# Closing columns of the Winograd-transformed planes, and the border count that the tensor and vector engines wait for, in a mixed direct/Winograd quantised 3x3 convolution

A Trainium2 kernel in raw Bass, reviewed for correctness before it was run.

## The reference

~~~python
import numpy as np
import jax
import jax.numpy as jnp
def _softmax(x, axis=-1):
    return jax.nn.softmax(x, axis=axis)
def _gelu(x):
    return jax.nn.gelu(x, approximate=True)
def _silu(x):
    return jax.nn.silu(x)
def _sigmoid(x):
    return jax.nn.sigmoid(x)
def _layernorm(x, axis=-1, eps=1e-5):
    m = jnp.mean(x, axis=axis, keepdims=True)
    v = jnp.var(x, axis=axis, keepdims=True)
    return (x - m) / jnp.sqrt(v + eps)
def _scatter_add(tgt, idx, src, axis=0):
    return tgt.at[idx].add(src)
def _segment_sum(src, seg, n):
    return jax.ops.segment_sum(src, seg, n)
kernel_name = 'mk_conv_seq_d1_conv_nchw128_1a1f66'
def setup_inputs(seed: int = 0):
    np.random.seed(seed)
    _w = jnp.asarray
    def _rec_inputs():
        import jax
        import jax.numpy as jnp
        _gk = jax.random.key(seed)
        x = -0.0003957 + 1 * jax.random.normal(jax.random.fold_in(_gk, 1), (32, 128, 56, 56), jnp.float32)
        return x
    x = _rec_inputs()
    def _L0_conv_setup():
        import jax, jax.numpy as jnp
        import numpy as np
        POOL_K = 8
        THRESH = 0.05
        EPS = 1e-05
        def _round_ste(x):
            return x + jax.lax.stop_gradient(jnp.round(x) - x)
        def _quant_act_uint(x, scale, bits):
            n = 2.0 ** bits - 1.0
            return jnp.clip(_round_ste(x / scale), 0.0, n) * scale
        def _quant_weight_per_oc(w, bits):
            n = 2.0 ** (bits - 1) - 1.0
            s = jnp.max(jnp.abs(w), axis=(1, 2, 3), keepdims=True) / n
            return jnp.clip(_round_ste(w / s), -n, n) * s
        def _conv(x, w):
            return jax.lax.conv_general_dilated(x, w, window_strides=(1, 1), padding=((1, 1), (1, 1)), dimension_numbers=('NCHW', 'OIHW', 'NCHW'))
        def _predictor_mask(x):
            B, C, H, W = x.shape
            pooled = x.reshape(B, C, H // POOL_K, POOL_K, W // POOL_K, POOL_K).mean(axis=(3, 5))
            m = pooled >= THRESH
            m = jnp.repeat(jnp.repeat(m, POOL_K, axis=2), POOL_K, axis=3)
            return jax.lax.stop_gradient(m)
        key = jax.random.key(seed)
        k1, k2, k3 = jax.random.split(key, 3)
        x = jax.random.normal(k1, (32, 128, 56, 56), jnp.float32)
        w_high = jax.random.normal(k2, (128, 128, 3, 3), jnp.float32) * 0.05
        w_low = jax.random.normal(k3, (128, 128, 3, 3), jnp.float32) * 0.05
        return {'x': x, 'w_high': w_high, 'w_low': w_low, 'act_scale_high': jnp.float32(0.02), 'act_scale_low': jnp.float32(0.04)}
    _L0_conv_all = _L0_conv_setup()
    _L0_conv_in = {k: v for k, v in _L0_conv_all.items() if k in ('w_high', 'w_low', 'act_scale_high', 'act_scale_low', )}
    del _L0_conv_all
    return {
        "x": x,
        "L0_conv_w_high": _L0_conv_in["w_high"],
        "L0_conv_w_low": _L0_conv_in["w_low"],
        "L0_conv_act_scale_high": _L0_conv_in["act_scale_high"],
        "L0_conv_act_scale_low": _L0_conv_in["act_scale_low"],
    }
def reference(x, L0_conv_w_high, L0_conv_w_low, L0_conv_act_scale_high, L0_conv_act_scale_low):
    import jax
    import jax.numpy as jnp
    def _L0_conv_ref(x, w_high, w_low, act_scale_high, act_scale_low):
        import jax, jax.numpy as jnp
        import numpy as np
        POOL_K = 8
        THRESH = 0.05
        EPS = 1e-05
        def _round_ste(x):
            return x + jax.lax.stop_gradient(jnp.round(x) - x)
        def _quant_act_uint(x, scale, bits):
            n = 2.0 ** bits - 1.0
            return jnp.clip(_round_ste(x / scale), 0.0, n) * scale
        def _quant_weight_per_oc(w, bits):
            n = 2.0 ** (bits - 1) - 1.0
            s = jnp.max(jnp.abs(w), axis=(1, 2, 3), keepdims=True) / n
            return jnp.clip(_round_ste(w / s), -n, n) * s
        def _conv(x, w):
            return jax.lax.conv_general_dilated(x, w, window_strides=(1, 1), padding=((1, 1), (1, 1)), dimension_numbers=('NCHW', 'OIHW', 'NCHW'))
        def _predictor_mask(x):
            B, C, H, W = x.shape
            pooled = x.reshape(B, C, H // POOL_K, POOL_K, W // POOL_K, POOL_K).mean(axis=(3, 5))
            m = pooled >= THRESH
            m = jnp.repeat(jnp.repeat(m, POOL_K, axis=2), POOL_K, axis=3)
            return jax.lax.stop_gradient(m)
        mask = _predictor_mask(x)
        x_high = jnp.where(mask, x, EPS)
        x_low = jnp.where(mask, EPS, x)
        y_high = _conv(_quant_act_uint(x_high, act_scale_high, 8), _quant_weight_per_oc(w_high, 8))
        y_low = _conv(_quant_act_uint(x_low, act_scale_low, 4), _quant_weight_per_oc(w_low, 4))
        return y_high + y_low
    def _gn(v, G=32, eps=1e-5):
        B_, C_, H_, W_ = v.shape
        g = v.reshape(B_, G, C_ // G, H_, W_)
        m = jnp.mean(g, axis=(2, 3, 4), keepdims=True)
        s = jnp.var(g, axis=(2, 3, 4), keepdims=True)
        return ((g - m) / jnp.sqrt(s + eps)).reshape(v.shape)
    def _ln_c(v, eps=1e-6):
        m = jnp.mean(v, axis=1, keepdims=True)
        s = jnp.var(v, axis=1, keepdims=True)
        return (v - m) / jnp.sqrt(s + eps)
    def _ln_t(v, eps=1e-5):
        m = jnp.mean(v, axis=-1, keepdims=True)
        s = jnp.var(v, axis=-1, keepdims=True)
        return (v - m) / jnp.sqrt(s + eps)
    def _to_tokens(v):
        B_, C_, H_, W_ = v.shape
        return v.reshape(B_, C_, H_ * W_).transpose(0, 2, 1)
    def _from_tokens(t, like):
        B_, C_, H_, W_ = like.shape
        return t.transpose(0, 2, 1).reshape(B_, C_, H_, W_)
    x = _L0_conv_ref(x, L0_conv_w_high, L0_conv_w_low, L0_conv_act_scale_high, L0_conv_act_scale_low)
    return x
_drawn_inputs = setup_inputs
def setup_inputs(seed=0):
    import zlib
    import numpy as np
    out = dict(_drawn_inputs(seed))
    spreads = {}
    factors = {}
    for name, (base, spread) in spreads.items():
        noise = np.random.default_rng([zlib.crc32(name.encode()), seed]).standard_normal(out[name].shape)
        drawn = base * np.exp(spread * noise) if base else spread * noise
        out[name] = jnp.asarray(drawn.astype(out[name].dtype))
    for name, factor in factors.items():
        out[name] = (out[name] * factor).astype(out[name].dtype)
    return out
~~~

## The kernel before

This version read memory that it had not written, or went out of bounds:

~~~text
RuntimeError: Attempt to read data for sbuf tensor v1_h0 (id: 23) accessed memory that's partially uninitialized
~~~

~~~python
from contextlib import ExitStack
import concourse.bass as bass
from concourse import mybir
ALU = mybir.AluOpType
ACT = mybir.ActivationFunctionType
AX = mybir.AxisListType
F32 = mybir.dt.float32
F16 = mybir.dt.float16
I16 = mybir.dt.int16
POOL = 8
THRESH = 0.05
EPS = 1e-5
TAPS = 9
BITS = {"h": (8, 8), "l": (4, 4)}
def conv_program(nc, x, w_high, w_low, scale_high, scale_low, y):
    B, C, H, W = x.shape
    OC = w_high.shape[0]
    P = 128
    assert C == P and OC == P and H == 56 and W % POOL == 0 and B % 2 == 0 and B >= 6
    BY, BX = H // POOL, W // POOL
    HW = H * W
    ROWS = POOL
    N = ROWS * W
    assert N <= 512
    PITCH = W + 2
    PLANE = (H + 2) * PITCH + 4
    PAIRS = 4
    BANDS = (("direct", 16), ("winograd", 0), ("direct", 40), ("winograd", 24), ("direct", 48))
    WINO = [row for kind, row in BANDS if kind == "winograd"]
    NW = len(WINO)
    WSTEP = (WINO[1] - WINO[0]) * PITCH
    UNITS = [(row, j) for kind, row in BANDS for j in ((None,) if kind == "direct" else range(4))]
    NU = len(UNITS)
    FIRST_STORE = 24
    FIRST_APPLY = 4
    EXTRA = 2 * 3
    MATS = TAPS + EXTRA
    xd = x.rearrange("b c h w -> b c (h w)")
    yd = y.rearrange("b c h w -> b c (h w)")
    with ExitStack() as ctx:
        def sb(name, shape, dt):
            return ctx.enter_context(nc.sbuf_tensor(name, shape, dt))
        def sem(name):
            return ctx.enter_context(nc.semaphore(name))
        psum = ctx.enter_context(nc.psum_tensor("psum", [P, 2 * PAIRS, 512], F32))
        xbuf = [sb(f"xbuf{p}", [P, HW], F32) for p in range(2)]
        ybuf = [sb(f"ybuf{p}", [P, HW], F32) for p in range(2)]
        half_sum = sb("half_sum", [P, BY, POOL // 2 * W], F32)
        rounded = {k: sb(f"rounded_{k}", [P, HW], I16) for k in "hl"}
        clipped = {k: sb(f"clipped_{k}", [P, HW], F16) for k in "hl"}
        plane = {k: [sb(f"plane_{k}{p}", [P, PLANE], F16) for p in range(2)] for k in "hl"}
        v03 = {k: [sb(f"v03_{k}{p}", [P, NW, (2 * ROWS + 1) * PITCH + 4], F16) for p in range(2)] for k in "hl"}
        v1 = {k: [sb(f"v1_{k}{p}", [P, NW, ROWS * PITCH + 4], F16) for p in range(2)] for k in "hl"}
        v2 = {k: [sb(f"v2_{k}{p}", [P, NW, ROWS * PITCH + 4], F16) for p in range(2)] for k in "hl"}
        pooled = sb("pooled", [P, BY, BX], F32)
        mask = {k: sb(f"mask_{k}", [P, BY, W], F16) for k in "hl"}
        parts = [sb(f"parts{w}", [P, 4, N], F32) for w in range(NW)]
        sums = sb("sums", [P, 2, N], F32)
        PART_AT = (0, 2, 3, 1)
        wraw = {k: sb(f"wraw_{k}", [P, C, TAPS], F32) for k in "hl"}
        wint = {k: sb(f"wint_{k}", [P, C, TAPS], I16) for k in "hl"}
        wq = {k: sb(f"wq_{k}", [P, MATS, C], F16) for k in "hl"}
        g02 = {k: sb(f"g02_{k}", [P, 3, C], F16) for k in "hl"}
        half_g1 = {k: sb(f"half_g1_{k}", [P, 3, C], F16) for k in "hl"}
        wT = {k: sb(f"wT_{k}", [P, MATS, OC], F16) for k in "hl"}
        ident = sb("ident", [P, P], F16)
        zero = sb("zero", [P, 1], F16)
        act_scale = {k: sb(f"act_scale_{k}", [P, 1], F32) for k in "hl"}
        inv_act = {k: sb(f"inv_act_{k}", [P, 1], F32) for k in "hl"}
        eps_int = {k: sb(f"eps_int_{k}", [P, 1], I16) for k in "hl"}
        q_eps = {k: sb(f"q_eps_{k}", [P, 1], F32) for k in "hl"}
        neg_q_eps = {k: sb(f"neg_q_eps_{k}", [P, 1], F32) for k in "hl"}
        w_max = {k: sb(f"w_max_{k}", [P, 1], F32) for k in "hl"}
        w_scale = {k: sb(f"w_scale_{k}", [P, 1], F32) for k in "hl"}
        w_inv = {k: sb(f"w_inv_{k}", [P, 1], F32) for k in "hl"}
        w_sum = {k: sb(f"w_sum_{k}", [P, 1], F32) for k in "hl"}
        out_scale = {k: sb(f"out_scale_{k}", [P, 1], F32) for k in "hl"}
        neg_out_scale = {k: sb(f"neg_out_scale_{k}", [P, 1], F32) for k in "hl"}
        bias_part = {k: sb(f"bias_part_{k}", [P, 1], F32) for k in "hl"}
        bias = sb("bias", [P, 1], F32)
        s_scales = sem("scales_loaded")
        s_w = {k: sem(f"w_loaded_{k}") for k in "hl"}
        s_ident = sem("ident_ready")
        s_chain = sem("setup_chain")
        s_act = sem("act_scales_ready")
        s_border = sem("borders_ready")
        s_out_scales = sem("out_scales_ready")
        s_wq = {k: sem(f"wq_ready_{k}") for k in "hl"}
        s_wt = {k: sem(f"w_transposed_{k}") for k in "hl"}
        s_wT = {k: sem(f"wT_ready_{k}") for k in "hl"}
        s_x = [sem(f"x_loaded{p}") for p in range(2)]
        s_half = sem("half_sums_ready")
        s_pooled = sem("x_pooled")
        s_mask = sem("masks_ready")
        s_round = {k: sem(f"rounded_ready_{k}") for k in "hl"}
        s_clip = {k: sem(f"clipped_ready_{k}") for k in "hl"}
        s_plane = {k: sem(f"plane_ready_{k}") for k in "hl"}
        s_v = {k: sem(f"v_ready_{k}") for k in "hl"}
        s_high = sem("high_product")
        s_low = sem("low_product")
        s_part = sem("high_scaled")
        s_both = sem("both_scaled")
        s_sums = sem("sums_ready")
        s_merged = sem("band_merged")
        s_stored = [sem(f"y_stored{p}") for p in range(2)]
        block = ctx.enter_context(nc.Block())
        def rows(buf, at, count, step=1):
            return buf[:, at:at + count * step * PITCH].rearrange("p (h s w) -> p h s w", s=step, w=PITCH)[:, :, 0, 0:W]
        def moving(k, p, row, j, t):
            if j is None:
                return rows(plane[k][p], (row + t // 3) * PITCH + 1 + t % 3, ROWS)
            w = WINO.index(row)
            if j in (1, 2):
                return rows((v1, v2)[j - 1][k][p][:, w, :], 1 + t, ROWS)
            return rows(v03[k][p][:, w, :], (j // 3) * PITCH + 1 + t, ROWS, 2)
        def stationary(k, j, t):
            if j is None:
                return wT[k][:, t, :]
            return wT[k][:, {0: 0, 1: TAPS, 2: TAPS + 3, 3: 6}[j] + t, :]
        def first_image(n):
            return isinstance(n, int) and n == 0
        def early(n):
            return isinstance(n, int) and n < 2
        def loaded(i):
            return 16 * i + 16
        def over_images(eng, body):
            body(0, 0, 2)
            body(0, 1, 2)
            with eng.Fori(1, B // 2 - 1) as i:
                body(i, 0, 2)
                body(i, 1, 2)
            body(B // 2 - 1, 0, 1)
            body(B // 2 - 1, 1, 0)
        @block.sync
        def _(sp):
            sp.dma_start(wraw["h"][:, :, :].rearrange("p c t -> p (c t)"),
                         w_high.rearrange("o c a b -> o (c a b)")).then_inc(s_w["h"], 16)
            sp.dma_start(xbuf[0][:, :], xd[0, :, :]).then_inc(s_x[0], 16)
            sp.dma_start(wraw["l"][:, :, :].rearrange("p c t -> p (c t)"),
                         w_low.rearrange("o c a b -> o (c a b)")).then_inc(s_w["l"], 16)
            sp.dma_start(xbuf[1][:, :], xd[1, :, :]).then_inc(s_x[1], 16)
            def step(i, p, after):
                n = 2 * i + p
                cut = FIRST_STORE * W
                all_units, all_bands = n * NU + NU, n * NW + NW
                if not isinstance(i, int):
                    all_units, all_bands = sp.snap(all_units), sp.snap(all_bands)
                sp.wait_ge(s_merged, n * NW + 1)
                sp.dma_start(yd[bass.ds(n, 1), :, 0:cut].rearrange("b c n -> (b c) n"),
                             ybuf[p][:, 0:cut]).then_inc(s_stored[p], 16)
                if after == 2:
                    sp.wait_ge(s_half, n + 1)
                    sp.wait_ge(s_round["l"], n + 1)
                    sp.dma_start(xbuf[p][:, :], xd[bass.ds(n + 2, 1), :, :].rearrange("b c n -> (b c) n")
                                 ).then_inc(s_x[p], 16)
                sp.wait_ge(s_merged, all_bands)
                sp.wait_ge(s_both, all_units)
                sp.dma_start(yd[bass.ds(n, 1), :, cut:HW].rearrange("b c n -> (b c) n"),
                             ybuf[p][:, cut:HW]).then_inc(s_stored[p], 16)
            with sp.Fori(0, B // 2 - 1) as i:
                step(i, 0, 2)
                step(i, 1, 2)
            step(B // 2 - 1, 0, 1)
            step(B // 2 - 1, 1, 0)
            for p in range(2):
                sp.wait_ge(s_stored[p], 32 * (B // 2))
        @block.gpsimd
        def _(pool):
            nc.gpsimd.memset(zero[:, :], 0.0).then_inc(s_ident, 1)
            nc.gpsimd.memset(ident[:, :], 0.0).then_inc(s_ident, 1)
            pool.wait_ge(s_ident, 2)
            nc.gpsimd.affine_select(out=ident[:, :], in_=ident[:, :], compare_op=ALU.not_equal, fill=1.0,
                                    base=0, pattern=[[-1, P]], channel_multiplier=1).then_inc(s_ident, 1)
            pool.wait_ge(s_act, 1)
            for k in "hl":
                for p in range(2):
                    top = plane[k][p][:, 0:PITCH + 2]
                    sides = plane[k][p][:, 2 * PITCH:(H + 1) * PITCH].rearrange("p (h w) -> p h w", w=PITCH)[:, :, 0:2]
                    bottom = plane[k][p][:, (H + 1) * PITCH:PLANE]
                    for part in (top, sides, bottom):
                        shape = list(part.shape)
                        src = zero[:, :].to_broadcast(shape) if len(shape) == 2 else \
                            zero[:, :].unsqueeze(2).to_broadcast(shape)
                        nc.gpsimd.tensor_scalar(part, src, neg_q_eps[k][:, 0:1], None, ALU.add
                                                ).then_inc(s_border, 1)
            def half_sums(i, p):
                n = 2 * i + p
                pool.wait_ge(s_x[p], loaded(i))
                if not first_image(n):
                    pool.wait_ge(s_pooled, n)
                halves = xbuf[p][:, :].rearrange("p (a y w) -> p a y w", a=BY, y=2)
                nc.gpsimd.tensor_tensor(half_sum[:, :, :], halves[:, :, 0, :], halves[:, :, 1, :], ALU.add
                                        ).then_inc(s_half, 1)
            def merge(n, p, w):
                last_unit = UNITS.index((WINO[w], 3))
                part = parts[w]
                pool.wait_ge(s_both, n * NU + last_unit + 1)
                for e, op in enumerate((ALU.add, ALU.subtract)):
                    nc.gpsimd.tensor_tensor(sums[:, e, :], part[:, PART_AT[1], :], part[:, PART_AT[2], :], op
                                            ).then_inc(s_sums, 1)
                pool.wait_ge(s_sums, 2 * (n * NW + w + 1))
                out = ybuf[p][:, WINO[w] * W:(WINO[w] + 2 * ROWS) * W]
                nc.gpsimd.tensor_tensor(out.rearrange("p (h e w) -> p e h w", e=2, w=W),
                                        part[:, 0:2, :].rearrange("p e (h w) -> p e h w", w=W),
                                        sums[:, :, :].rearrange("p e (h w) -> p e h w", w=W), ALU.add
                                        ).then_inc(s_merged, 1)
            half_sums(0, 0)
            half_sums(0, 1)
            def body(i, p, after):
                n = 2 * i + p
                if not early(n):
                    pool.wait_ge(s_stored[p], 32 * i)
                merge(n, p, 0)
                if after == 2:
                    half_sums(i + 1, p)
                merge(n, p, 1)
            over_images(pool, body)
        @block.tensor
        def _(pe):
            pe.wait_ge(s_ident, 3)
            for n, k in enumerate("hl"):
                pe.wait_ge(s_wq[k], 4)
                for t in range(MATS):
                    bank = psum[:, 2 * n + t // 8, :].bitcast(F16)
                    last = nc.tensor.transpose(bank[:, (t % 8) * OC:(t % 8 + 1) * OC], wq[k][:, t, :], ident[:, :])
                    if t == 7 or t == MATS - 1:
                        last.then_inc(s_wt[k], 1)
            for k in "hl":
                pe.wait_ge(s_wT[k], 2)
            pe.wait_ge(s_border, 12)
            def body(i, p, _):
                n = 2 * i + p
                for u, (row, j) in enumerate(UNITS):
                    pair = u % PAIRS
                    back = PAIRS if u >= PAIRS else NU - max(c for c in range(NU) if c % PAIRS == pair) + u
                    if u >= PAIRS or not first_image(n):
                        pe.wait_ge(s_both, n * NU + u - back + 1)
                    for k, done in (("h", s_high), ("l", s_low)):
                        if u == 0:
                            pe.wait_ge(s_plane[k], 2 * n + 2)
                        if j == 0 and row == WINO[0]:
                            pe.wait_ge(s_v[k], 3 * n + 3)
                        count = TAPS if j is None else 3
                        for t in range(count):
                            last = nc.tensor.matmul(psum[:, 2 * pair + (k == "l"), 0:N], stationary(k, j, t),
                                                    moving(k, p, row, j, t), start=(t == 0), stop=(t == count - 1))
                        last.then_inc(done, 1)
            over_images(pe, body)
        @block.scalar
        def _(act):
            for k, s in (("h", scale_high), ("l", scale_low)):
                act.dma_start(act_scale[k][:, :], s.to_broadcast([P, 1])).then_inc(s_scales, 16)
            def quantise(k, i, p):
                act.wait_ge(s_x[p], loaded(i))
                n = 2 * i + p
                if not first_image(n):
                    act.wait_ge(s_clip[k], n)
                nc.scalar.activation(rounded[k][:, :], xbuf[p][:, :], ACT.Relu,
                                     scale=inv_act[k][:, 0:1]).then_inc(s_round[k], 1)
            act.wait_ge(s_act, 1)
            quantise("h", 0, 0)
            quantise("l", 0, 0)
            for n, k in enumerate("hl"):
                for m, (t0, t1) in enumerate(((0, 8), (8, MATS))):
                    act.wait_ge(s_wt[k], m + 1)
                    bank = psum[:, 2 * n + m, :].bitcast(F16)
                    nc.scalar.copy(wT[k][:, t0:t1, :], bank[:, 0:(t1 - t0) * OC].rearrange("p (t o) -> p t o", o=OC)
                                   ).then_inc(s_wT[k], 1)
            act.wait_ge(s_out_scales, 1)
            def body(i, p, after):
                n = 2 * i + p
                for u, (row, j) in enumerate(UNITS):
                    if after and u == 0:
                        quantise("h", i + p, 1 - p)
                    if after and u == 5:
                        quantise("l", i + p, 1 - p)
                    if u == 0 and not early(n):
                        act.wait_ge(s_stored[p], 32 * i)
                    if j == 0 and not first_image(n):
                        act.wait_ge(s_merged, (n - 1) * NW + WINO.index(row) + 1)
                    dst = ybuf[p][:, row * W:row * W + N] if j is None else parts[WINO.index(row)][:, PART_AT[j], :]
                    act.wait_ge(s_high, n * NU + u + 1)
                    nc.scalar.activation(dst, psum[:, 2 * (u % PAIRS), 0:N], ACT.Identity,
                                         bias=0.0 if j in (1, 2) else bias[:, 0:1],
                                         scale=(neg_out_scale if j == 3 else out_scale)["h"][:, 0:1]
                                         ).then_inc(s_part, 1)
            over_images(act, body)
        @block.vector
        def _(dve):
            chain = [0]
            def link(ins):
                chain[0] += 1
                ins.then_inc(s_chain, 1)
                dve.wait_ge(s_chain, chain[0])
            dve.wait_ge(s_scales, 32)
            for k in "hl":
                top = 2.0 ** BITS[k][0] - 1.0
                link(nc.vector.reciprocal(inv_act[k][:, :], act_scale[k][:, :]))
                link(nc.vector.tensor_scalar(eps_int[k][:, :], inv_act[k][:, :], EPS, 0.0, ALU.mult, ALU.max))
                link(nc.vector.tensor_scalar(q_eps[k][:, :], eps_int[k][:, :], top, None, ALU.min))
                last = nc.vector.tensor_scalar(neg_q_eps[k][:, :], q_eps[k][:, :], -1.0, None, ALU.mult)
                if k == "h":
                    link(last)
                else:
                    last.then_inc(s_act, 1)
            def quantise_weights(k):
                top = 2.0 ** (BITS[k][1] - 1) - 1.0
                dve.wait_ge(s_w[k], 16)
                link(nc.vector.tensor_reduce(w_max[k][:, :], wraw[k][:, :, :].rearrange("p c t -> p (c t)"), AX.X,
                                             ALU.max, apply_absolute_value=True))
                link(nc.vector.tensor_scalar(w_scale[k][:, :], w_max[k][:, :], 1.0 / top, None, ALU.mult))
                link(nc.vector.reciprocal(w_inv[k][:, :], w_scale[k][:, :]))
                link(nc.vector.tensor_scalar(wint[k][:, :, :], wraw[k][:, :, :], w_inv[k][:, 0:1], None, ALU.mult))
                nc.vector.tensor_scalar(wq[k][:, 0:TAPS, :].rearrange("p t c -> p c t"), wint[k][:, :, :], top, -top,
                                        ALU.min, ALU.max).then_inc(s_wq[k], 1)
                dve.wait_ge(s_wq[k], 1)
                nc.vector.tensor_tensor(g02[k][:, :, :], wq[k][:, 0:3, :], wq[k][:, 6:9, :], ALU.add
                                        ).then_inc(s_chain, 1)
                chain[0] += 1
                link(nc.vector.tensor_scalar(half_g1[k][:, :, :], wq[k][:, 3:6, :], 0.5, None, ALU.mult))
                for m, op in enumerate((ALU.add, ALU.subtract)):
                    at = TAPS + 3 * m
                    nc.vector.scalar_tensor_tensor(wq[k][:, at:at + 3, :], g02[k][:, :, :], 0.5, half_g1[k][:, :, :],
                                                   ALU.mult, op).then_inc(s_wq[k], 1)
                link(nc.vector.tensor_reduce(w_sum[k][:, :], wq[k][:, 0:TAPS, :].rearrange("p t c -> p (t c)"), AX.X,
                                             ALU.add))
                link(nc.vector.tensor_tensor(out_scale[k][:, :], w_scale[k][:, :], act_scale[k][:, :], ALU.mult))
                link(nc.vector.tensor_scalar(neg_out_scale[k][:, :], out_scale[k][:, :], -1.0, None, ALU.mult))
                link(nc.vector.tensor_tensor(bias_part[k][:, :], w_sum[k][:, :], q_eps[k][:, :], ALU.mult))
                nc.vector.tensor_tensor(bias_part[k][:, :], bias_part[k][:, :], out_scale[k][:, :], ALU.mult
                                        ).then_inc(s_wq[k], 1)
            def pool_image(n):
                dve.wait_ge(s_half, n + 1)
                nc.vector.tensor_reduce(pooled[:, :, :],
                                        half_sum[:, :, :].rearrange("p a (y b x) -> p a b y x", b=BX, x=POOL),
                                        AX.XY, ALU.add).then_inc(s_pooled, 1)
            def masks(n):
                dve.wait_ge(s_pooled, n + 1)
                for k, op in (("h", ALU.is_ge), ("l", ALU.is_lt)):
                    nc.vector.tensor_scalar(
                        mask[k][:, :, :].rearrange("p a (b x) -> p (a b) x", x=POOL),
                        pooled[:, :, :].rearrange("p a b -> p (a b)").unsqueeze(2).to_broadcast([P, BY * BX, POOL]),
                        1.0 / POOL ** 2, THRESH, ALU.mult, op).then_inc(s_mask, 1)
            def clip(k, n):
                dve.wait_ge(s_round[k], n + 1)
                nc.vector.tensor_scalar(clipped[k][:, :], rounded[k][:, :], 2.0 ** BITS[k][0] - 1.0,
                                        q_eps[k][:, 0:1], ALU.min, ALU.subtract).then_inc(s_clip[k], 1)
            def apply_mask(k, n, p, part):
                a0, a1 = ((0, FIRST_APPLY), (FIRST_APPLY, BY))[part]
                if part == 0:
                    dve.wait_ge(s_clip[k], n + 1)
                    dve.wait_ge(s_mask, 2 * n + 2)
                    if not early(n):
                        dve.wait_ge(s_low, (n - 1) * NU)
                inside = rows(plane[k][p], PITCH + 2 + a0 * POOL * PITCH, (a1 - a0) * POOL)
                nc.vector.tensor_tensor(
                    inside.rearrange("p (a y) w -> p a y w", y=POOL),
                    clipped[k][:, a0 * POOL * W:a1 * POOL * W].rearrange("p (a y w) -> p a y w", y=POOL, w=W),
                    mask[k][:, a0:a1, :].unsqueeze(2).to_broadcast([P, a1 - a0, POOL, W]),
                    ALU.mult).then_inc(s_plane[k], 1)
            def transform(k, n, p, which):
                if which == 0:
                    dve.wait_ge(s_plane[k], 2 * n + 2)
                def source(r, count, step):
                    flat = plane[k][p][:, :]
                    at = (WINO[0] + r) * PITCH
                    if step == 1:
                        return bass.AP(flat.tensor, flat.offset + at, [list(flat.ap[0]), [WSTEP, NW], [1, count * PITCH]])
                    return bass.AP(flat.tensor, flat.offset + at,
                                   [list(flat.ap[0]), [WSTEP, NW], [step * PITCH, count], [1, PITCH]])
                if which == 0:
                    nc.vector.tensor_tensor(v03[k][p][:, :, 0:2 * ROWS * PITCH], source(0, 2 * ROWS, 1),
                                            source(2, 2 * ROWS, 1), ALU.subtract).then_inc(s_v[k], 1)
                else:
                    dst, op = ((v1, ALU.add), (v2, ALU.subtract))[which - 1]
                    nc.vector.tensor_tensor(
                        dst[k][p][:, :, 0:ROWS * PITCH].rearrange("p b (h w) -> p b h w", w=PITCH),
                        source(2, ROWS, 2), source(1, ROWS, 2), op).then_inc(s_v[k], 1)
            quantise_weights("h")
            pool_image(0)
            masks(0)
            for k in "hl":
                clip(k, 0)
            for k in "hl":
                for part in range(2):
                    apply_mask(k, 0, 0, part)
                if k == "h":
                    quantise_weights("l")
                    dve.wait_ge(s_wq["l"], 4)
                    nc.vector.tensor_tensor(bias[:, :], bias_part["h"][:, :], bias_part["l"][:, :], ALU.add
                                            ).then_inc(s_out_scales, 1)
            for k in "hl":
                if k == "h":
                    dve.wait_ge(s_border, 12)
                for which in range(3):
                    transform(k, 0, 0, which)
            def ahead(u, m, q):
                if u == 0:
                    pool_image(m)
                    masks(m)
                if u == 1:
                    clip("h", m)
                if u == 3:
                    apply_mask("h", m, q, 0)
                if u == 5:
                    apply_mask("h", m, q, 1)
                    transform("h", m, q, 0)
                if u == 6:
                    transform("h", m, q, 1)
                if u == 7:
                    transform("h", m, q, 2)
                if u == 8:
                    clip("l", m)
                if u == 9:
                    apply_mask("l", m, q, 0)
                if u == 10:
                    apply_mask("l", m, q, 1)
                    for which in range(3):
                        transform("l", m, q, which)
            def body(i, p, after):
                n = 2 * i + p
                for u, (row, j) in enumerate(UNITS):
                    if after:
                        ahead(u, n + 1, 1 - p)
                    dve.wait_ge(s_low, n * NU + u + 1)
                    dve.wait_ge(s_part, n * NU + u + 1)
                    part = ybuf[p][:, row * W:row * W + N] if j is None else parts[WINO.index(row)][:, PART_AT[j], :]
                    nc.vector.scalar_tensor_tensor(part, psum[:, 2 * (u % PAIRS) + 1, 0:N],
                                                   (neg_out_scale if j == 3 else out_scale)["l"][:, 0:1],
                                                   part, ALU.mult, ALU.add).then_inc(s_both, 1)
            over_images(dve, body)
def kernel(x, L0_conv_w_high, L0_conv_w_low, L0_conv_act_scale_high, L0_conv_act_scale_low):
    import numpy as np
    import concourse.bacc as bacc
    from concourse.bass_utils import run_bass_kernel_spmd
    nc = bacc.Bacc("TRN2", target_bir_lowering=False, num_devices=1)
    arrays, args = {}, []
    for name, a in (("x", x), ("w_high", L0_conv_w_high), ("w_low", L0_conv_w_low),
                    ("act_scale_high", L0_conv_act_scale_high), ("act_scale_low", L0_conv_act_scale_low)):
        a = np.ascontiguousarray(a)
        if a.ndim < 2:
            a = a.reshape(1, 1)
        arrays[name] = a
        args.append(nc.dram_tensor(name, a.shape, mybir.dt.from_np(a.dtype), kind="ExternalInput").ap())
    b, _, h, w = arrays["x"].shape
    y = nc.dram_tensor("y", (b, arrays["w_high"].shape[0], h, w), F32, kind="ExternalOutput").ap()
    conv_program(nc, *args, y)
    result = run_bass_kernel_spmd(nc, [arrays], core_ids=[0])
    return result.results[0]["y"]
~~~

## The change

The row-wise Winograd bands keep their transformed inputs in flat buffers with a pitch of 58, so the right-hand border of the last row falls just past the region that the transform writes. The change has GpSimd fill those closing elements once at start-up: zero in the two difference buffers `v03` and `v2`, and twice the border value in the sum buffer `v1`. Each fill increments `s_border`. The tensor and vector engines now wait for the new total, `BORDERS`, before they read the planes.

~~~diff
--- before.py
+++ after.py
@@ -34,8 +34,9 @@
     FIRST_STORE = 24
     FIRST_APPLY = 4
     EXTRA = 2 * 3
     MATS = TAPS + EXTRA
+    BORDERS = 4 * 6
     xd = x.rearrange("b c h w -> b c (h w)")
     yd = y.rearrange("b c h w -> b c (h w)")
     with ExitStack() as ctx:
         def sb(name, shape, dt):
@@ -182,8 +183,13 @@
                         src = zero[:, :].to_broadcast(shape) if len(shape) == 2 else \
                             zero[:, :].unsqueeze(2).to_broadcast(shape)
                         nc.gpsimd.tensor_scalar(part, src, neg_q_eps[k][:, 0:1], None, ALU.add
                                                 ).then_inc(s_border, 1)
+                    for buf, at in ((v03, 2 * ROWS * PITCH), (v2, ROWS * PITCH)):
+                        nc.gpsimd.memset(buf[k][p][:, :, at:at + 2], 0.0).then_inc(s_border, 1)
+                    closing = v1[k][p][:, :, ROWS * PITCH:ROWS * PITCH + 2]
+                    nc.gpsimd.tensor_scalar(closing, zero[:, :].unsqueeze(2).to_broadcast(list(closing.shape)),
+                                            neg_q_eps[k][:, 0:1], 2.0, ALU.add, ALU.mult).then_inc(s_border, 1)
             def half_sums(i, p):
                 n = 2 * i + p
                 pool.wait_ge(s_x[p], loaded(i))
                 if not first_image(n):
@@ -226,9 +232,9 @@
                     if t == 7 or t == MATS - 1:
                         last.then_inc(s_wt[k], 1)
             for k in "hl":
                 pe.wait_ge(s_wT[k], 2)
-            pe.wait_ge(s_border, 12)
+            pe.wait_ge(s_border, BORDERS)
             def body(i, p, _):
                 n = 2 * i + p
                 for u, (row, j) in enumerate(UNITS):
                     pair = u % PAIRS
@@ -390,9 +396,9 @@
                     nc.vector.tensor_tensor(bias[:, :], bias_part["h"][:, :], bias_part["l"][:, :], ALU.add
                                             ).then_inc(s_out_scales, 1)
             for k in "hl":
                 if k == "h":
-                    dve.wait_ge(s_border, 12)
+                    dve.wait_ge(s_border, BORDERS)
                 for which in range(3):
                     transform(k, 0, 0, which)
             def ahead(u, m, q):
                 if u == 0:
~~~

## The check

The check is the build for the chip, then a run in the instruction-level simulator with its race detector on. The run must end, and the outputs must be finite and agree with the reference within bounds. The ways it can end:

A. it passes
B. a data race: two accesses to the same memory (SBUF, PSUM or DRAM) that nothing orders, a PSUM bank conflict among them
C. a semaphore race: a wait that different increments can meet, or an increment or clear that is not ordered with a wait and can change what the wait sees
D. deadlock or hang: instructions wait on each other for ever, whether the build finds the cycle, the simulator stops, or the run times out
E. NaN or inf turns up in an output or on the way
F. wrong values: finite, but they differ from the reference by more than the check allows
G. a read of memory that was never written or still holds another tile's data, or an access out of bounds
H. the build refuses the kernel: no space, an operand or instruction that the hardware rules do not allow, or a check of the builder such as low-precision accumulation
I. the chip stops the program with an error

## The review, before the run

**Uninitialised reads (the area of the change).**
- `v03`: the transform writes 0..927. For j=3 and t=2, `rows(...)` reads 58+1+2+7·116+55 = 928 at most. The memset covers 928..929 for both bands.
- `v1` and `v2`: the transform writes 0..463, and the reads reach 1+2+7·58+55 = 464. The fills cover 464..465.
- Both `p` and both `k` are inside the loop, so all eight `v1`/`v2` buffers and all four `v03` buffers are covered.
- Slices stay in bounds: 989 of 990, 467 of 468, and 3367 of 3368 for the plane.
- Plane: `top` (0..59), `sides` (offsets 0 and 1 of rows 2..56), `bottom` (3306..3367) and the inside region tile the whole buffer.

**Fill values.** The missing element is padded column 57, where both source rows hold `neg_q_eps`. The differences are 0 and the sum is 2·`neg_q_eps`; `(0 + neg_q_eps) * 2.0` gives that. The interior closing columns of `v1`, at (h+1)·58, also add two border elements, so they agree.

**`s_border` count.** There are three plane parts, two memsets and one `tensor_scalar` per (k, p), which is 6·4 = 24 = `BORDERS`. Both waits use it, and only GpSimd increments it. GpSimd waits for `s_act` first and for nothing later, so no cycle appears. The vector engine's writes to 0..927 follow its wait.

**PSUM.** Eleven units use four bank pairs. For u≥4 the wait names unit u−4. For pair 0 at u=0, back is 3, so the wait is 11n−2, which is unit 8 of the previous image. For pair 3, back is 7, so the wait is 11n−3, which is unit 7. `s_both` follows `s_part`, so both readers are done. ScalarE reads even banks and VectorE odd ones, which meets the bank rule on the Trainium skill's PSUM page.

**Reuse of buffers.**
- `plane` and `v*`: `s_low >= (n-1)*NU` covers all matmuls of image n−2.
- `xbuf`: the reload waits for `s_half` and `s_round["l"]`; ScalarE runs the "h" pass before the "l" pass.
- `rounded` waits for `s_clip`, `half_sum` for `s_pooled`, `parts` for `s_merged`, and `ybuf` for `s_stored[p] >= 32*i`.
- `s_stored` takes two DMAs per image, but every wait names the full total. The next image's first store needs a merge that comes after those waits.
- Store 0:24 rows: `merge(n, p, 0)` waits for five units, which include direct row 16. The second store waits for all units and both bands.

**Deadlock.** `ahead(0)` for n+1 needs `half_sums(n+1)`, which GpSimd issues in body n−1 after band 0. Its load needs `s_round["l"] >= n`, already produced in body n−2. `clip("l")` at u=8 follows ScalarE's pass at u=5. The last bodies (15,0,1) and (15,1,0) neither load nor pool past image 31, and the final wait is 512 = 16·32.

**Numerics.** y0 = m0+m1+m2 and y1 = m1−m2−m3 match `PART_AT`, `neg_out_scale` and the bias on j=0 and j=3 only. Half-integers up to 190.5 and sums up to 510 are exact in fp16. With these scales `q_eps` rounds to 0. Rounding by int16 conversion and multiplying by a reciprocal can move a few ties by one step.

**Build.** The new operands are small fp16 SBUF patterns at even offsets, and the `tensor_scalar` takes one pointer and one immediate. SBUF use is about 191 KB per partition and does not change.

**Least trusted place.** `sums` in `merge`: the next band's first add overwrites it with no wait on the third op's read. Both run in order on GpSimd, and each core touches only its own partitions, so this write-after-read is safe. The merge and every later image lie past the point where the earlier run stopped, so they have no run behind them yet.

Chances: A 84%, B 5%, C 2%, D 2%, E 1%, F 3%, G 2%, H 1%, I 0%.

Forecast: A

## The result

The version failed with a data race.

~~~text
RaceCondition: Single-core race (core 0)
WRITE(sums) without proper synchronization with prior op READ(sums) which is Pool instruction #41, but this WRITE is only synchronized with Pool instructions through #40.
Prior Instruction I-193 :  PL TensorTensor wait:S[sums_ready]>=4 out=[dt.float32@ybuf0_set+1344:[[3136, 128], [56, 2], [112, 8], [1, 56]]] in=[dt.float32@parts1_set:[[1792, 128], [1, 896]], dt.float32@sums_set:[[896, 128], [1, 896]]] op=AluOpType.add  update:S[band_merged]++1
Current Instruction I-195 :  PL TensorTensor wait:S[both_scaled]>=16 out=[dt.float32@sums_set:[[896, 128], [1, 448]]] in=[dt.float32@parts0_set+896:[[1792, 128], [1, 448]], dt.float32@parts0_set+1344:[[1792, 128], [1, 448]]] op=AluOpType.add  update:S[sums_ready]++1
~~~

## The repair

A later version passed the same check. Against the failing version:

~~~diff
--- before.py
+++ after.py
@@ -56,7 +56,7 @@
         pooled = sb("pooled", [P, BY, BX], F32)
         mask = {k: sb(f"mask_{k}", [P, BY, W], F16) for k in "hl"}
         parts = [sb(f"parts{w}", [P, 4, N], F32) for w in range(NW)]
-        sums = sb("sums", [P, 2, N], F32)
+        sums = [sb(f"sums{w}", [P, 2, N], F32) for w in range(NW)]
         PART_AT = (0, 2, 3, 1)
         wraw = {k: sb(f"wraw_{k}", [P, C, TAPS], F32) for k in "hl"}
         wint = {k: sb(f"wint_{k}", [P, C, TAPS], I16) for k in "hl"}
@@ -201,14 +201,16 @@
                 last_unit = UNITS.index((WINO[w], 3))
                 part = parts[w]
                 pool.wait_ge(s_both, n * NU + last_unit + 1)
+                if not first_image(n):
+                    pool.wait_ge(s_merged, (n - 1) * NW + w + 1)
                 for e, op in enumerate((ALU.add, ALU.subtract)):
-                    nc.gpsimd.tensor_tensor(sums[:, e, :], part[:, PART_AT[1], :], part[:, PART_AT[2], :], op
+                    nc.gpsimd.tensor_tensor(sums[w][:, e, :], part[:, PART_AT[1], :], part[:, PART_AT[2], :], op
                                             ).then_inc(s_sums, 1)
                 pool.wait_ge(s_sums, 2 * (n * NW + w + 1))
                 out = ybuf[p][:, WINO[w] * W:(WINO[w] + 2 * ROWS) * W]
                 nc.gpsimd.tensor_tensor(out.rearrange("p (h e w) -> p e h w", e=2, w=W),
                                         part[:, 0:2, :].rearrange("p e (h w) -> p e h w", w=W),
-                                        sums[:, :, :].rearrange("p e (h w) -> p e h w", w=W), ALU.add
+                                        sums[w][:, :, :].rearrange("p e (h w) -> p e h w", w=W), ALU.add
                                         ).then_inc(s_merged, 1)
             half_sums(0, 0)
             half_sums(0, 1)
~~~

## Which parts matter

Each of these was run through the same check:

- only the part of the repair at lines 204 to 205 (from `for e, op in enumerate((ALU.add, ALU.subtract)):`) of the failing version: was refused by the build ("IndexError: too many indices for AP: access pattern is 2-dimensional, but 3 were indexed /   line 225, in _: over_images(pool, body) /   line 128, in over_images: body(0, 0, 2)")
- only the part of the repair at lines 211 to 211 (from `sums[:, :, :].rearrange("p e (h w) -> p e h w", w=W), ALU.add`) of the failing version: was refused by the build ("IndexError: too many indices for AP: access pattern is 2-dimensional, but 3 were indexed /   line 223, in _: over_images(pool, body) /   line 128, in over_images: body(0, 0, 2)")
- the repair without its part at lines 59 to 59 (from `sums = sb("sums", [P, 2, N], F32)`) of the failing version: was refused by the build ("IndexError: too many indices for AP: access pattern is 2-dimensional, but 3 were indexed /   line 225, in _: over_images(pool, body) /   line 128, in over_images: body(0, 0, 2)")

## Why

**The fault.** `sums = sb("sums", [P, 2, N], F32)` is one buffer shared by every call of `merge`. Each call writes it twice, in `nc.gpsimd.tensor_tensor(sums[:, e, :], ...)`, and reads it in the final add. The read is ordered after the writes by `pool.wait_ge(s_sums, 2 * (n * NW + w + 1))`. `merge` holds no wait that orders the next call's writes after that read. The final add raises `s_merged`, but GpSimd does not wait on it directly.

**Placing the two instructions.** I-193 waits for `sums_ready>=4`, and 2·(n·2+w+1) = 4 with `ybuf0` as output gives n=0, w=1. I-195 waits for `both_scaled>=16`, and 11·1+4+1 = 16 gives n=1, w=0. So the final add of band 1 of image 0 may still be reading `sums` when the first add of band 0 of image 1 overwrites `sums[:, 0, :]`.

**What GpSimd knows at I-195.**
- `s_sums >= 4` proves that the two adds before I-193 have finished. This fits the tool's "through #40", one short of #41.
- `s_both >= 16` passes through ScalarE's `act.wait_ge(s_merged, (n - 1) * NW + WINO.index(row) + 1)`. For n=1 and row 0 that is `s_merged >= 1`, the first merge only. The read in question is the second merge.
- Image 1 is `early`, so there is no `s_stored` wait. For later images that wait covers only image n−2.

The gap therefore recurs from one image to the next.

**Why the first reuse was not reported.** Between bands 0 and 1 of image 0 stands `half_sums(1, 0)`. It waits for a load that the sync engine issues only after `sp.wait_ge(s_merged, n * NW + 1)`. That proves the first merge finished. In the last two images `half_sums` is absent, and the code shows no order between the two bands there either. The run stopped before reaching them.

**The change under review** does not touch `merge`. The run got past the earlier stop, and the later version passed with the fills and `BORDERS` unchanged. The race was already in the older code, behind that stop.

**The repair.** `sums` becomes one buffer per band, and both uses become `sums[w]`. The last reader of `sums[w]` is then `merge` of the same band one image earlier. The inserted `pool.wait_ge(s_merged, (n - 1) * NW + w + 1)` names exactly that merge. This creates a real order, so it is a cure rather than a way to quiet the check.

The split is essential to this form. With one buffer, the inserted wait at n=1, w=0 asks for 1, while the reader is merge number 2 (argued from the code, not run). Conversely, after the split, the `s_both` wait already implies the same count through ScalarE's `s_merged` wait. The explicit wait may thus be redundant (not run).

**What the partial runs show.** All three were refused by the build, because `sums[w]` needs the list and each of them kept the single tensor. They show that neither changed use can stand without the list. They do not separate the split from the inserted wait. A single `sums` with `pool.wait_ge(s_merged, n * NW + w)` before the adds should also do (not run).

## On a chip

Harm on a chip looks unlikely, but no run shows it. The Trainium skill's page "GPSIMD Engine Reference" says that core k serves its own 16 partitions and starts the next instruction when it has finished its share of the last; the hazard measured there is reading partitions that a different core wrote. Here each core overwrites only partitions that it read itself, and the page does not treat this write-after-read case explicitly.

## The review in hindsight

The review named the exact place: "the next band's first add overwrites it with no wait on the third op's read". It then closed it with "Both run in order on GpSimd, and each core touches only its own partitions, so this write-after-read is safe", gave B 5 percent and forecast A.

That step answered whether the chip would go wrong, while the check includes a race detector. It assumed without checking that the detector accepts program order on one engine as an order.

The code hinted otherwise, though with waits that mainly guard reads after writes. `merge` itself waits on `s_sums` between GpSimd instructions on the same partitions, and the vector engine's `link` waits after its own instructions. `transform` waits on `s_plane`, which only the vector engine raises.

Arithmetic would have finished the job. The review noted that `parts` waits for `s_merged`. Following that wait for image 1, band 0 gives `s_merged >= 1`, while the pending reader of `sums` is the second merge. No other GpSimd wait before that write supplies the missing count.

The work on the fills, `BORDERS` and the closing columns was right: the run got past them, and the later version passed with them unchanged.

## What to carry to other kernels

For each scratch buffer written again by the same engine, name the last reader and find a semaphore wait or an explicit drain that proves that reader complete, directly or through other engines. In this check, program order on GpSimd did not count. Put the trip's numbers into the wait: a count that covers the previous use of another buffer can be one short for a shared one. When a change removes an early stop, review the old code after that stop as if it were new.
